# A change to a kernel

A Trainium2 kernel in raw Bass. Each change is traced through the code before it is run; then its result is given, and at the end why.

## The inputs

From the reference program:

~~~python
kernel_name = 'mk_adj_preln_d1_adj_r2_d31cf9'
_drawn_inputs = setup_inputs
def setup_inputs(seed: int=0):
    np.random.seed(seed)
    _w = jnp.asarray
    def _rec_inputs():
        import jax
        import jax.numpy as jnp
        _gk = jax.random.key(seed)
        x = 7.22e-05 + 1 * jax.random.normal(jax.random.fold_in(_gk, 1), (32, 256, 512), jnp.float32)
        _w = (1.0 + jnp.arange(256, dtype=jnp.float32)) ** (-0.5)
        _w = _w / _w.mean()
        _pij = jnp.clip(0.03125 * _w[:, None] * _w[None, :], 0.0, 1.0)
        _a = jax.random.uniform(jax.random.fold_in(_gk, 2), (32, 256, 256)) < _pij
        _a = jnp.logical_or(_a, jnp.swapaxes(_a, -1, -2))
        _a = jnp.logical_or(_a, jnp.eye(256, dtype=bool))
        _af = _a.astype(jnp.float32)
        _af = _af * jax.random.uniform(jax.random.fold_in(_gk, 3), (32, 256, 256), jnp.float32, 0.05, 4.42607)
        adj = _af
        return (x, adj)
    x, adj = _rec_inputs()
    def _L0_gnn_setup():
        import jax, jax.numpy as jnp
        import numpy as np
        NUM_HEADS = 16
        key = jax.random.key(seed)
        ks = jax.random.split(key, 7)
        B, N, D = (16, 256, 512)
        return {'x': jax.random.normal(ks[0], (B, N, D), dtype=jnp.float32), 'spatial_encoding': jax.random.normal(ks[1], (B, N, N), dtype=jnp.float32), 'edge_encoding': jax.random.normal(ks[2], (B, N, N), dtype=jnp.float32), 'Wq': jax.random.normal(ks[3], (D, D), dtype=jnp.float32) * D ** (-0.5), 'Wk': jax.random.normal(ks[4], (D, D), dtype=jnp.float32) * D ** (-0.5), 'Wv': jax.random.normal(ks[5], (D, D), dtype=jnp.float32) * D ** (-0.5), 'Wo': jax.random.normal(ks[6], (D, D), dtype=jnp.float32) * D ** (-0.5)}
    _L0_gnn_all = _L0_gnn_setup()
    _L0_gnn_in = {k: v for k, v in _L0_gnn_all.items() if k in ('Wq', 'Wk', 'Wv', 'Wo')}
    del _L0_gnn_all
    return {'x': x, 'adj': adj, 'L0_gnn_Wq': _L0_gnn_in['Wq'], 'L0_gnn_Wk': _L0_gnn_in['Wk'], 'L0_gnn_Wv': _L0_gnn_in['Wv'], 'L0_gnn_Wo': _L0_gnn_in['Wo']}
def setup_inputs(seed=0):
    import zlib
    import numpy as np
    out = dict(_drawn_inputs(seed))
    spreads = {}
    factors = {'L0_gnn_Wq': 2.92, 'L0_gnn_Wk': 2.868}
    for name, (base, spread) in spreads.items():
        noise = np.random.default_rng([zlib.crc32(name.encode()), seed]).standard_normal(out[name].shape)
        drawn = base * np.exp(spread * noise) if base else spread * noise
        out[name] = jnp.asarray(drawn.astype(out[name].dtype))
    for name, factor in factors.items():
        out[name] = (out[name] * factor).astype(out[name].dtype)
    return out
~~~

## The kernel

This version passes the check below. Parts that the changes do not touch are left out, as marked.

~~~python
from contextlib import ExitStack
import concourse.bass as bass
from concourse import mybir
ALU = mybir.AluOpType
ACT = mybir.ActivationFunctionType
AX_X = mybir.AxisListType.X
F32 = mybir.dt.float32
F32R = mybir.dt.float32r
F16 = mybir.dt.float16
I32 = mybir.dt.int32
P = 128
HEADS = 16
EPS = 1e-5
GREATEST = 3.4e38
EXPONENT = 0x7F800000
LEAST_SCALE = 2.0 ** -100
W_TOP, SUM_TOP, H_TOP = 2.0 ** 14, 2.0 ** 15, 2.0 ** 9
PRODUCTS = {"qk": 24, "v": 12, "y": 12, "h": 4, "o": 4}
JOBS = {
# ... lines 20 to 49 stand in the diff
                if j[4] == PRODUCTS[j[0]]]
    return [(kind, n, d - 1) for kind, n, d, _, end in JOBS[HEADS - 1]
            if end == PRODUCTS[kind] and not (first and d < 1)]
def attention_block(nc, x, adj, wq, wk, wv, wo_t, out):
    B, N, D = x.shape
    NT = N // P
    KT = D // P
    HD = D // HEADS
    G = P // HD
    HALF = D // 2
    HH = HEADS // 2
# ... lines 61 to 63 left out
    QUADS = HEADS // 4
    UNTOP = 1.0 / (W_TOP * H_TOP)
    V_UNTOP = 1.0 / (2.0 * SUM_TOP)
    HALF_SCALE = 0.5 * float(D) ** -0.5
    STACKED = 16 * 3
# ... lines 69 to 72 left out
    with ExitStack() as ctx:
        def sb(name, shape, dt=F32):
            return ctx.enter_context(nc.sbuf_tensor(name, shape, dt))
        def psum(name):
            return ctx.enter_context(nc.psum_tensor(name, [P, 512], F32))
        def sem(name):
            return ctx.enter_context(nc.semaphore(name))
# ... lines 80 to 86 stand in the diff
        x_in = sb("x_in", [P, NT, D])
        x_res = sb("x_res", [P, NT, D])
        h = sb("h", [P, NT, D])
        y = sb("y", [P, NT, D])
# ... lines 91 to 103 left out
        mask = sb("mask", [P, 4 * NT])
        factor = sb("factor", [P, 4 * NT])
        o_raw = [sb(f"o_raw{i}", [P, 2, 2 * NT, VW - 1]) for i in range(2)]
        probs = [sb(f"probs{i}", [P, NT, N]) for i in range(2)]
# ... lines 108 to 118 stand in the diff
        var_eps = sb("var_eps", [P, NT])
        minus_mean = sb("minus_mean", [P, NT])
        minus_half = sb("minus_half", [P, NT])
        rstd = sb("rstd", [P, NT])
        ident = sb("ident", [P, P])
        s_ps = [psum(f"s_ps{i}") for i in range(3)]
        pT_ps = [psum(f"pT_ps{i}") for i in range(2)]
        o_ps = psum("o_ps")
        job_ps = [psum(f"job_ps{i}") for i in range(2)] + [s_ps[0], pT_ps[1]]
        turn_ps = [pT_ps, s_ps[0:2], [s_ps[2], o_ps]]
        TURN_BANKS = [0, 1, 2, 1, 0, 2]
        w_loaded = [[sem(f"w_loaded{i}_{half}") for half in range(2)] for i in range(3)]
        wo_loaded = [sem(f"wo_loaded{half}") for half in range(2)]
        w_extent, w_sum, w_scales = sem("w_extent"), sem("w_sum"), sem("w_scales")
        w_clamped, w_floored = sem("w_clamped"), sem("w_floored")
        first_scaled, w_scaled, w_turned = sem("first_scaled"), sem("w_scaled"), sem("w_turned")
        first_high, first_split = sem("first_high"), sem("first_split")
        w_high, w_split = sem("w_high"), sem("w_split")
        q_scales = sem("q_scales")
        wo_high, wo_split = sem("wo_high"), sem("wo_split")
        ident_zero, constants = sem("ident_zero"), sem("constants")
        x_loaded, adj_loaded, res_loaded = sem("x_loaded"), sem("adj_loaded"), sem("res_loaded")
        adj_copied = sem("adj_copied")
        stats_done, moments = sem("stats_done"), sem("moments")
        mean_turned, eps_added = sem("mean_turned"), sem("eps_added")
        rstd_ready, h_ready = sem("rstd_ready"), sem("h_ready")
        h_high, h_split = sem("h_high"), sem("h_split")
        h_turned = [sem(f"h_turned{t}") for t in range(NT)]
# ... lines 147 to 154 stand in the diff
        pv_done, folded1 = sem("pv_done"), sem("folded1")
        folded2 = sem("folded2")
        some_ready, rcp_ready = sem("some_ready"), sem("rcp_ready")
        masked, factor_ready, o_ready = sem("masked"), sem("factor_ready"), sem("o_ready")
        o_added = sem("o_added")
        o_copied, y_ready = sem("o_copied"), sem("y_ready")
        last_turned, last_high, last_taken = sem("last_turned"), sem("last_high"), sem("last_taken")
        last_added, last_o, last_ended, last_y = sem("last_added"), sem("last_o"), sem("last_ended"), sem("last_y")
        stored = [sem(f"stored{i}") for i in range(NT)]
        went_on = {e: sem(f"went_on_{e}") for e in ("dve", "pool", "sp")}
        block = ctx.enter_context(nc.Block())
        def settled(engine, name):
            engine.sem_inc(went_on[name], 1)
        def weight_waits(engine, i, half):
            engine.wait_ge(w_split, TURNS.index((i, half)) - 1)
        def bank(kind, n, b):
            if kind == "h":
                return 1 - n
            if isinstance(b, int) and (kind, n, b) == ("y", 1, B - 1):
                return 1 - BANK[kind, n]
            if isinstance(b, int) and (kind, n, b) in OTHER_BANK:
                return 1 - BANK[kind, n]
            if isinstance(b, int) and (kind, n, b) == ("v", 0, 0):
                return 3
            return BANK[kind, n]
        def count(kind, n, b):
# ... lines 181 to 188 stand in the diff
                sp.wait_ge(taken["qk"], count("qk", 2 * half + 1, b))
                settled(sp, "sp")
                if not first:
                    sp.wait_ge(scores_ready, head_no(b, 0) + (HH * (half + 1) - HEADS))
                    settled(sp, "sp")
                for j in range(G):
# ... lines 195 to 210 stand in the diff
                if not first:
                    sp.wait_ge(ended["qk"], count("qk", 0, b - 1))
# ... lines 213 to 218 stand in the diff
                sp.dma_start(x_in[:, :, :], x_d[b]).then_inc(x_loaded, 16)
            def load_adj(b):
                sp.wait_ge(adj_copied, b)
                settled(sp, "sp")
                sp.dma_start(adj_in[:, :, :], adj_d[b]).then_inc(adj_loaded, 16)
            sp.dma_start(x_in[:, :, :], x_d[0]).then_inc(x_loaded, 16)
# ... lines 225 to 228 left out
            sp.dma_start(adj_in[:, :, :], adj_d[0]).then_inc(adj_loaded, 16)
            load_tokens(1)
            for half in range(2):
                sp.dma_start(wo_in[half][:, :, :],
                             wo_t.rearrange("(k p) n -> p k n", p=P)[:, 2 * half:2 * half + 2, :]
                             ).then_inc(wo_loaded[half], 16)
            sp.dma_start(x_res[:, :, :], x_d[0]).then_inc(res_loaded, 16)
# ... lines 236 to 239 left out
            def body(b, odd, first, last):
# ... lines 241 to 243 left out
                if not (first or last):
                    turn_tokens(b + 1, 1, 1 - odd, False)
                if not (first or last):
                    load_adj(b + 1)
# ... lines 248 to 262 stand in the diff
                sp.dma_start(out_d[b, :, t, :], y[:, t, :]).then_inc(stored[t], 16)
            body(0, 0, True, False)
            with sp.Fori(1, B - 3, 2) as b:
# ... lines 266 to 270 left out
            for t in range(NT):
                sp.wait_ge(last_y, t + 1)
                sp.dma_start(out_d[B - 1, :, t, :], y[:, t, :]).then_inc(stored[t], 16)
            for t in range(NT):
                sp.wait_ge(stored[t], 16 * B)
        @block.tensor
        def _(pe):
            last_in = {}
            def begin(kind, n, d, b):
                i = bank(kind, n, b + d)
                if i in last_in:
                    was, m, e = last_in[i]
                    pe.wait_ge(taken[was], count(was, m, b + e))
                last_in[i] = (kind, n, d)
            def product(dst, lhs, rhs, start, stop):
                terms = [(k, a, c) for k in range(KT) for a, c in ((0, 0), (0, 1), (1, 0))]
                for i in range(max(start, 0), min(stop, len(terms))):
# ... lines 288 to 294 stand in the diff
                if start == 0:
                    begin(kind, n, d, b)
                if kind == "h":
# ... lines 298 to 302 left out
                elif kind == "qk":
                    half = PRODUCTS["qk"] // 2
                    early = isinstance(b, int) and b + d == 0
                    if n == 0 and start == 0:
                        if early:
                            pe.wait_ge(taken["h"], 1)
# ... lines 309 to 324 left out
                elif kind == "o":
                    if start == 0:
                        pe.wait_ge(o_ready, (b + d) * QUADS + 2 * (n + 1))
                    for k, t in [divmod(i, NT) for i in range(start, stop)]:
                        end = nc.tensor.transpose(ps[:, k * N + t * P:k * N + (t + 1) * P],
                                                  o[:, t, (2 * n + k) * P:(2 * n + k + 1) * P], ident[:, :])
                else:
                    half = PRODUCTS["y"] // 2
# ... lines 333 to 342 stand in the diff
            def scores(b, hh, early=False):
# ... lines 344 to 350 stand in the diff
                for t in range(NT):
                    end = nc.tensor.matmul(s_ps[SCORE_BANK[hh]][:, t * N:(t + 1) * N], stack[:, 0, t * P:(t + 1) * P],
                                           stack[:, 1, :], start=True, stop=True)
                end.then_inc(scores_ready, 1)
            def transpose_probs(b, hh, early):
# ... lines 356 to 358 left out
                elif hh == 1:
                    pe.wait_ge(taken["v"], count("v", 0, 0))
# ... lines 361 to 365 left out
            def values(b, hh, early):
                if hh % HH == 0:
                    pe.wait_ge(taken["v"], count("v", 2 * (hh // HH) + 1, b))
# ... lines 369 to 371 left out
                for t in range(NT):
                    q = (hh % 2) * NT + t
                    ps = o_ps[:, q * P:(q + 1) * P]
# ... lines 375 to 414 left out
            weight_waits(pe, WK, 1)
# ... lines 416 to 418 left out
            weight_waits(pe, WV, 0)
            job("v", 0, 0, 0, 12, 0)
            weight_waits(pe, WV, 1)
            scores(0, 2, True)
            job("v", 1, 0, 0, 12, 0)
            def body(b, odd, first, last):
                for hh in range(HEADS):
                    transpose_probs(b, hh, first and hh < 2)
                    if hh + AHEAD < HEADS:
# ... lines 428 to 433 stand in the diff
                        elif not first:
# ... lines 435 to 440 stand in the diff
                body(b, b % 2, b == 0, b == B - 1)
            def last_turn(k):
                if k == 2:
                    pe.wait_ge(o_ready, (B - 1) * QUADS + 3)
# ... lines 445 to 450 left out
            def last_product(n, start, stop):
                if start == 0:
                    begin("y", n, -1, B)
                    pe.wait_ge(taken["o"], count("o", 0, B - 1))
                elif start == 6:
# ... lines 456 to 462 stand in the diff
            last_turn(2)
            last_product(0, 0, 6)
            for hh in range(HEADS - 2, HEADS):
                values(B - 1, hh, False)
# ... lines 467 to 473 left out
        def _(act):
            def scale_first_weight():
                act.wait_ge(w_scales, 1)
                for k in range(2):
                    end = nc.scalar.activation(w_in[WQ][:, k, :], w_in[WQ][:, k, :], ACT.Copy,
                                               scale=w_scale[:, WQ, UNSCALE, k:k + 1])
# ... lines 480 to 489 left out
            def high_weight(i, half):
                at = TURNS.index((i, half))
                act.wait_ge(w_turned, at + 1)
                for j in range(2):
                    end = nc.scalar.activation(w_hi[i][:, 2 * j:2 * j + 2, half * HALF:(half + 1) * HALF],
                                               turn_ps[TURN_BANKS[at]][j][:, :].rearrange("p (k n) -> p k n", k=2), ACT.Copy)
                    if at < 2:
                        end.then_inc(first_high, 1)
# ... lines 498 to 504 stand in the diff
                if kind == "y" and not (isinstance(b, int) and b == 0):
                    act.wait_ge(stored[n], b * 16)
                act.wait_ge(ended[kind], count(kind, n, b))
                if kind == "h":
                    nc.scalar.activation(hT[0][:, :, 2 * n:2 * n + 2, :].rearrange("p t k c -> p t (k c)"),
                                         ps[:, :].rearrange("p (t c) -> p t c", t=NT),
                                         ACT.Relu).then_inc(high["h"], 1)
                elif kind == "qk":
                    nc.scalar.activation(qk_parts[:, n // 2, 1, n % 2, :], ps[:, 0:N], ACT.Copy,
                                         scale=q_scale[:, n:n + 1])
                    nc.scalar.activation(qk_parts[:, n // 2, 2, n % 2, :], ps[:, N:2 * N], ACT.Copy,
                                         scale=UNTOP).then_inc(high["qk"], 1)
                elif kind == "v":
                    t, half = n % NT, n // NT
                    if not early:
                        act.wait_ge(pv_done, head_no(b, 0) + (HH * (half + 1) - HEADS))
                    nc.scalar.activation(v_parts[:, t, half * HH:(half + 1) * HH, 0:HD],
# ... lines 522 to 531 stand in the diff
                    act.wait_ge(o_ready, b * QUADS + (pair // 2 - 1))
                nc.scalar.activation(o_raw[pair // 2 % 2][:, pair % 2, :, :],
                                     o_ps[:, :].rearrange("p (q c) -> p q c", c=P)[:, :, 0:LOW + HD],
                                     ACT.Copy).then_inc(o_copied, 1)
            def exponentials(b, hh, early):
# ... lines 537 to 539 left out
                for t in range(NT):
                    end = nc.scalar.activation(probs[hh % 2][:, t, :], minus[hh // 2 % 2][:, hh % 2, t, :], ACT.Exp,
                                               bias=bounds[:, hh // 2 % 4, 2 * (hh % 2) + t, BOUND:BOUND + 1],
                                               scale=-1.0)
# ... lines 544 to 581 left out
            def body(b, first, nearly, last):
                for hh in range(HEADS):
# ... lines 584 to 594 left out
                    elif not last:
                        exponentials(b + 1, 0, False)
                    for kind, n, d in ended_before(hh, first, last):
# ... lines 598 to 605 stand in the diff
                    if hh == HEADS - 3 and first:
# ... lines 607 to 614 stand in the diff
            body(B - 2, False, True, False)
# ... lines 616 to 623 stand in the diff
                dve.wait_ge(x_loaded, (b + 1) * 16)
                for t in tiles:
                    end = nc.vector.bn_stats(stats[:, t, :], x_in[:, t, :])
                end.then_inc(stats_done, 1)
            def moments_of(b, steps):
                dve.wait_ge(stats_done, steps)
                settled(dve, "dve")
                for t in range(NT):
                    end = nc.vector.bn_aggr(mean_var[:, t, :], stats[:, t, :])
                end.then_inc(moments, 1)
            def weight_extent(i, half):
                part = slice(2 * half, 2 * half + 2)
                dve.wait_ge(w_loaded[i][half], 16)
                nc.vector.tensor_reduce(w_scale[:, i, EXTENT, part], w_in[i][:, part, :], AX_X, ALU.max,
                                        apply_absolute_value=True).then_inc(w_extent, 1)
# ... lines 639 to 676 left out
            def take(kind, n, b):
                if kind == "y":
                    return
                ps = job_ps[bank(kind, n, b)]
                dve.wait_ge(high[kind], count(kind, n, b))
                if kind == "h":
                    low = hT[0][:, :, KT + 2 * n:KT + 2 * n + 2, :].rearrange("p t k c -> p t (k c)")
                    nc.vector.scalar_tensor_tensor(low, ps[:, :].rearrange("p (t c) -> p t c", t=NT), 0.0,
                                                   hT[0][:, :, 2 * n:2 * n + 2, :].rearrange("p t k c -> p t (k c)"),
                                                   ALU.max, ALU.subtract).then_inc(taken["h"], 1)
                elif kind == "qk":
# ... lines 688 to 690 left out
                    nc.vector.scalar_tensor_tensor(parts[:, 3, :], ps[:, N:2 * N], UNTOP,
                                                   parts[:, 2, :].bitcast(F32),
                                                   ALU.mult, ALU.subtract).then_inc(taken["qk"], 1)
                elif kind == "v":
                    t, half = n % NT, n // NT
                    part = v_parts[:, t, half * HH:(half + 1) * HH, :]
                    nc.vector.scalar_tensor_tensor(part[:, :, LOW:LOW + HD],
# ... lines 698 to 705 stand in the diff
                                               ALU.max, ALU.subtract).then_inc(h_split, 1)
            def shift(b, hh, early, fresh=False):
                pair = hh // 2
                if hh % 2 == 0 and not early:
                    dve.wait_ge(folded1, b * PAIRS + (pair - 1))
                    if hh % 4 == 0 and not fresh:
                        dve.wait_ge(some_ready, b * QUADS + (pair // 2 - 1))
# ... lines 713 to 727 left out
            def any_nonzero(b, quad, early=False, only=None):
                dve.wait_ge(folded2, b * PAIRS + 2 * (quad + 1))
                if not early:
                    dve.wait_ge(factor_ready, b * QUADS + (quad - 1))
                nc.vector.tensor_reduce(some[quad % 2][:, :], bounds[:, 2 * (quad % 2):2 * (quad % 2) + 2, :, :].rearrange(
                    "p r q c -> p (r q) c"), AX_X, ALU.max, apply_absolute_value=True).then_inc(some_ready, 1)
# ... lines 734 to 741 left out
            tokens_stats(0, range(NT))
            moments_of(0, 1)
            weight_extent(WQ, 0)
# ... lines 745 to 757 stand in the diff
            tokens_stats(1, range(NT))
            moments_of(1, 2)
            weight_scales(WV, 0)
            weight_scales(WV, 1)
            take("qk", 1, 0)
            dve.wait_ge(w_scales, 4)
# ... lines 764 to 772 left out
            def body(b, first, nearly, last):
                for hh in range(HEADS):
# ... lines 775 to 778 left out
                    if hh % 4 == 1 and not (first and hh == 1):
                        any_nonzero(*((b, hh // 4 - 1) if hh > 1 else (b - 1, QUADS - 1)), first and hh < 12)
                    for kind, n, d in ended_before(hh, first, last):
# ... lines 782 to 794 stand in the diff
                        low_tokens(1, hh - 1)
            body(0, True, False, False)
            with dve.Fori(1, B - 2) as b:
                body(b, False, False, False)
            body(B - 2, False, True, False)
# ... lines 800 to 807 stand in the diff
                sums = o_ps[:, :].rearrange("p (q c) -> p q c", c=P)
                any_nonzero(B - 1, quad, True, only=0)
                nc.vector.tensor_tensor(raw[:, 0, :, 0:HD], raw[:, 0, :, 0:HD], raw[:, 0, :, LOW:LOW + HD], ALU.add
                                        ).then_inc(last_added, 1)
                dve.wait_ge(pv_done, B * HEADS)
                nc.vector.reciprocal(row_scale[quad % 2][:, 2 * NT:], sums[:, :, ONES]).then_inc(rcp_ready, 1)
# ... lines 814 to 817 left out
                dve.wait_ge(rcp_ready, B * QUADS + 1)
                dve.wait_ge(o_ready, (B - 1) * QUADS + quad)
                nc.vector.scalar_tensor_tensor(factor[:, :], some[quad % 2][:, :], 0.0, row_scale[quad % 2][:, :],
                                               ALU.not_equal, ALU.mult).then_inc(last_added, 1)
                dve.wait_ge(last_added, 4)
                col = 4 * quad * HD
                nc.vector.tensor_tensor(
                    o[:, :, col:col + 4 * HD].rearrange("p t (h d) -> p h t d", h=4),
                    raw[:, :, :, 0:HD].rearrange("p r (h t) d -> p (r h) t d", h=2),
                    factor[:, :].rearrange("p (h t) -> p h t", h=4).unsqueeze(3).to_broadcast([P, 4, NT, HD]),
                    ALU.mult).then_inc(last_o, 1)
            def last_residual(t):
                if t == 0:
# ... lines 831 to 838 stand in the diff
            for t in range(NT):
                last_residual(t)
        @block.gpsimd
        def _(pool):
            nc.gpsimd.memset(ident[:, :], 0.0).then_inc(ident_zero, 1)
# ... lines 844 to 848 left out
            def normalise(b, first):
# ... lines 850 to 853 left out
                nc.gpsimd.tensor_scalar(var_eps[:, :], mean_var[:, :, 1], EPS, H_TOP ** -2, ALU.add,
                                        ALU.mult).then_inc(eps_added, 1)
# ... lines 856 to 868 left out
            def divide(b, quad):
                pool.wait_ge(some_ready, b * QUADS + (quad + 1))
# ... lines 871 to 873 left out
                pool.wait_ge(masked, b * QUADS + (quad + 1))
                pool.wait_ge(rcp_ready, b * QUADS + (quad + 1))
# ... lines 876 to 878 left out
                nc.gpsimd.tensor_tensor(raw[:, :, :, 0:HD], raw[:, :, :, 0:HD], raw[:, :, :, LOW:LOW + HD],
                                        ALU.add).then_inc(o_added, 1)
                pool.wait_ge(factor_ready, b * QUADS + (quad + 1))
                pool.wait_ge(o_added, b * QUADS + (quad + 1))
                col = 4 * quad * HD
                nc.gpsimd.tensor_tensor(
                    o[:, :, col:col + 4 * HD].rearrange("p t (h d) -> p h t d", h=4),
# ... lines 886 to 891 stand in the diff
                pool.wait_ge(taken["y"], count("y", t, b))
                nc.gpsimd.tensor_tensor(y[:, t, :], y[:, t, :], x_res[:, t, :], ALU.add).then_inc(y_ready, 1)
            def fold(b, pair, early):
# ... lines 895 to 897 left out
                nc.gpsimd.tensor_tensor(f1[:, :, :], src[:, :, 0:N // 2], src[:, :, N // 2:N],
                                        ALU.add).then_inc(folded1, 1)
                pool.wait_ge(folded1, b * PAIRS + (pair + 1))
                if not early:
                    pool.wait_ge(some_ready, b * QUADS + (pair // 2 - 1))
                nc.gpsimd.tensor_tensor(f2, f1[:, :, 0:N // 4], f1[:, :, N // 4:N // 2],
# ... lines 904 to 911 stand in the diff
                    end = nc.gpsimd.tensor_scalar(w_in[i][:, k, :], w_in[i][:, k, :],
                                                  w_scale[:, i, UNSCALE, k:k + 1], 1.0, ALU.mult, ALU.mult)
                end.then_inc(w_scaled, 1)
            def scale_out_weight(half):
                pool.wait_ge(wo_loaded[half], 16)
                for k in range(2):
                    row = wo_in[half][:, k, :]
                    end = nc.gpsimd.tensor_scalar(row, row, w_scale[:, WV, SCALE, 2 * half + k:2 * half + k + 1],
                                                  2.0 * SUM_TOP / H_TOP, ALU.mult, ALU.mult)
                end.then_inc(o_scaled, 1)
# ... lines 922 to 928 left out
            def body(b, first, nearly, last):
                for hh in range(HEADS):
                    if hh % 2 == 1:
# ... lines 932 to 935 left out
                        if hh in (5, 9, 13):
                            divide(b, hh // 4 - 1)
                        elif hh == 1 and not first:
# ... lines 939 to 946 stand in the diff
            body(0, True, False, False)
            with pool.Fori(1, B - 2) as b:
                body(b, False, False, False)
            body(B - 2, False, True, False)
# ... lines 951 to 972 left out
~~~

## The check

Each version is built for the chip and then run in the instruction-level simulator with its race detector on. The run must end, and the outputs must be finite and agree with the reference within bounds. A version can fail by a data race, a semaphore race, a deadlock, NaN or inf, wrong values, a read of memory that it has not written, or a refusal by the build. The simulator fills memory that was never written with NaN and refuses most reads of bytes that still belong to an earlier tile. The race detector takes semaphore waits and drains, with what follows from them, as order. Queue order serves between TensorE's matmuls and transposes, except in the row-tile case below; on another engine it does not order a compute instruction's write after an earlier compute instruction's read, whatever the distance. It also counts as data races, when nothing orders them, two engines on one PSUM bank and 32-partition quadrant, reads included; two matmuls from different row tiles of one tiling mode into one bank and quadrant; and two Pool instructions in which different Q7 cores both read or both write the same 16 partitions, the cores being counted from each operand's start partition. A wait on an engine's compute instruction covers its earlier compute instructions. Most reads of SBUF or PSUM bytes last written under another tensor's name are refused, padding included.

## Change 1, to the kernel above

~~~diff
--- before.py
+++ after.py
@@ -20,30 +20,33 @@
     0: [("qk", 3, 0, 0, 12)],
     1: [("qk", 3, 0, 12, 24), ("v", 2, 0, 0, 2)],
     2: [("v", 2, 0, 2, 12), ("v", 3, 0, 0, 3)],
-    3: [("v", 3, 0, 3, 12), ("o", 1, -1, 0, 4)],
-    4: [("y", 0, -1, 0, 6)],
-    5: [("y", 0, -1, 6, 12)],
-    6: [("qk", 0, 1, 0, 12)],
-    7: [("qk", 0, 1, 12, 24)],
-    8: [("qk", 1, 1, 0, 12)],
-    9: [("qk", 1, 1, 12, 24)],
+    3: [("v", 3, 0, 3, 12)],
+    4: [("qk", 0, 1, 0, 12)],
+    5: [("qk", 0, 1, 12, 24)],
+    6: [("qk", 1, 1, 0, 12)],
+    7: [("qk", 1, 1, 12, 24)],
+    8: [("y", 0, -1, 0, 6)],
+    9: [("y", 0, -1, 6, 12)],
     10: [("qk", 2, 1, 0, 12)],
     11: [("qk", 2, 1, 12, 24)],
     12: [("y", 1, -1, 0, 6)],
-    13: [("y", 1, -1, 6, 12), ("o", 0, 0, 0, 4)],
+    13: [("y", 1, -1, 6, 12)],
     14: [("v", 0, 1, 0, 12)],
     15: [("v", 1, 1, 0, 12)],
 }
+FIRST_JOBS = {**JOBS, 4: [], 5: [], 6: JOBS[4], 7: JOBS[5], 8: JOBS[6], 9: JOBS[7], 12: [], 13: []}
+LAST_JOBS = {**{hh: [j for j in JOBS[hh] if j[2] < 1] for hh in JOBS}, 13: JOBS[13] + [("o", 0, 0, 0, 4)]}
 ORDER = [j[:2] for hh in range(HEADS) for j in JOBS[hh] if j[3] == 0]
 BANK = {job: i % 2 for i, job in enumerate(ORDER)}
-OTHER_BANK = [("v", 1, 0), ("qk", 3, 0), ("v", 2, 0), ("v", 3, 0)]
-PER_BATCH = {"h": 2, "qk": 4, "v": 4, "o": 2, "y": 2}
+BANK["o", 0] = 0
+OTHER_BANK = [("qk", 2, 0), ("qk", 2, 1), ("v", 1, 0), ("qk", 3, 0), ("v", 2, 0), ("v", 3, 0)]
+PER_BATCH = {"h": 2, "qk": 4, "v": 4, "o": 0, "y": 2}
 AHEAD = 3
 SCORE_BANK = [hh % 3 for hh in range(HEADS - 1)] + [1]
 def bank_before(hh):
     return next(n for n in range(1, HEADS) if SCORE_BANK[hh - n] == SCORE_BANK[hh])
 def jobs_at(hh, first, last):
-    return [j for j in JOBS[hh] if not (first and j[2] < 0) and not (last and j[2] > 0)]
+    return (FIRST_JOBS if first else LAST_JOBS if last else JOBS)[hh]
 def ended_before(hh, first, last):
     if hh:
         return [j[:3] for j in jobs_at(hh - 1, first, last)
@@ -80,7 +83,7 @@
         WQ, WK, WV = range(3)
         w_hi = [sb(f"w_hi{i}", [P, KT, D], F16) for i in range(3)]
         w_lo = [sb(f"w_lo{i}", [P, KT, D], F16) for i in range(3)]
-        wo_hi, wo_lo = sb("wo_hi", [P, KT, D], F32R), sb("wo_lo", [P, KT, D], F32R)
+        wo_hi, wo_lo = sb("wo_hi", [P, KT, D], F16), sb("wo_lo", [P, KT, D], F16)
         w_in = [sb(f"w_in{i}", [P, KT, D]) for i in range(3)]
         TURNS = [(WQ, 0), (WK, 0), (WQ, 1), (WK, 1), (WV, 0), (WV, 1)]
         SUMMED = [(WQ, 1), (WV, 0), (WV, 1)]
@@ -108,11 +111,14 @@
         pT_hi = [sb(f"pT_hi{i}", [P, NT, N], F16) for i in range(4)]
         pT_lo = [sb(f"pT_lo{i}", [P, NT, N], F16) for i in range(4)]
         o = sb("o", [P, NT, D])
-        oT_hi = sb("oT_hi", [P, KT, N], F32R)
-        oT_lo = sb("oT_lo", [P, KT, N], F32R)
+        o_parts = sb("o_parts", [P, 2, NT, 2, HALF], F16)
+        oT = [sb(f"oT{n}", [P, NT, 2, 2, P], F16) for n in range(2)]
         w_scale = sb("w_scale", [P, 3, 3, KT])
         EXTENT, SCALE, UNSCALE = range(3)
         q_scale = sb("q_scale", [P, KT])
+        wo_extent = sb("wo_extent", [P, KT])
+        wo_top = sb("wo_top", [P, 1])
+        wo_scale, wo_unscale = sb("wo_scale", [P, 1]), sb("wo_unscale", [P, 1])
         wo_in = [sb(f"wo_in{half}", [P, 2, D]) for half in range(2)]
         stats = sb("stats", [P, NT, 6])
         mean_var = sb("mean_var", [P, NT, 2])
@@ -147,8 +153,10 @@
         ended = {k: sem(f"ended_{k}") for k in PER_BATCH}
         high = {k: sem(f"high_{k}") for k in PER_BATCH if k != "y"}
         taken = {k: sem(f"taken_{k}") for k in PER_BATCH}
-        o_scaled = sem("o_scaled")
-        stacked = [sem(f"stacked{j}") for j in range(G)]
+        o_scaled, o_high, o_split = sem("o_scaled"), sem("o_high"), sem("o_split")
+        o_turned = [sem(f"o_turned{n}") for n in range(2)]
+        wo_steps, wo_turned, wo_leveled = sem("wo_steps"), sem("wo_turned"), sem("wo_leveled")
+        stacked = [[sem(f"stacked{half}_{j}") for j in range(G)] for half in range(2)]
         late_stacked = [sem(f"late_stacked{j}") for j in range(G)]
         scores_ready, shifted, exp_done = sem("scores_ready"), sem("shifted"), sem("exp_done")
         pT_ready, pT_high, pT_split = sem("pT_ready"), sem("pT_high"), sem("pT_split")
@@ -181,8 +189,6 @@
             return b * PER_BATCH[kind] + (n + 1)
         def head_no(b, hh):
             return b * HEADS + hh
-        def stack_count(half, b):
-            return b * (2 * STACKED) + STACKED * (half + 1)
         @block.sync
         def _(sp):
             def stack(half, b, first):
@@ -195,16 +201,18 @@
                     for r, pair in enumerate((slice(1, 3), slice(0, 3, 2), slice(1, 4, 2))):
                         sp.dma_start(qk_stack[HD * r:HD * (r + 1), half, j, :, :, :].bitcast(F32),
                                      qk_parts[HD * j:HD * (j + 1), half, pair, :, :].bitcast(F32)
-                                     ).then_inc(stacked[j], 16)
+                                     ).then_inc(stacked[half][j], 16)
                     if first and j == 0:
                         turn_tokens(1, 1, 1, True)
+                    if half == 1 and j == 1 and not first:
+                        turn_outputs(b - 1, 1)
             def first_stack(n):
                 sp.wait_ge(taken["qk"], count("qk", n, 0))
                 for j in range(G):
                     for r, pair in enumerate((slice(1, 3), slice(0, 3, 2), slice(1, 4, 2))):
                         sp.dma_start(qk_stack[HD * r:HD * (r + 1), 0, j, :, n, :].bitcast(F32),
                                      qk_parts[HD * j:HD * (j + 1), 0, pair, n, :].bitcast(F32)
-                                     ).then_inc((stacked, late_stacked)[n][j], 16)
+                                     ).then_inc((stacked[0], late_stacked)[n][j], 16)
             def turn_tokens(b, t, odd, first):
                 sp.wait_ge(h_split, (b - 1) * NT + (t + 1))
                 settled(sp, "sp")
@@ -213,6 +221,12 @@
                     settled(sp, "sp")
                 sp.dma_start_transpose(hT[odd][:, t, :, :], h_parts[:, t, :, :].rearrange("p a d -> p (a d)")
                                        ).then_inc(h_turned[t], 16)
+            def turn_outputs(b, n):
+                sp.wait_ge(o_split, b * 2 + (n + 1))
+                settled(sp, "sp")
+                sp.dma_start_transpose(oT[n][:, :, :, :, :].rearrange("p t a k c -> p (t a k) c"),
+                                       o_parts[:, n, :, :, :].rearrange("p t a d -> p (t a d)")
+                                       ).then_inc(o_turned[n], 16)
             def load_tokens(b):
                 sp.wait_ge(h_ready, b)
                 settled(sp, "sp")
@@ -248,15 +262,16 @@
                 stack(1, b, first)
                 if first:
                     load_adj(1)
-                if not first:
-                    store(b - 1, 0)
                 if not last:
                     stack(0, b + 1, False)
                 if not ends:
                     turn_tokens(b + 2, 0, odd, False)
                 if not first:
+                    store(b - 1, 0)
                     store(b - 1, 1)
                     sp.dma_start(x_res[:, :, :], x_d[b]).then_inc(res_loaded, 16)
+                if not last:
+                    turn_outputs(b, 0)
             def store(b, t):
                 sp.wait_ge(y_ready, b * NT + (t + 1))
                 settled(sp, "sp")
@@ -288,7 +303,6 @@
                     k, a, c = terms[i]
                     end = nc.tensor.matmul(dst, lhs[a](k), rhs[c](k), start=i == 0, stop=i == len(terms) - 1)
                 return end
-            oT = (oT_hi, oT_lo)
             def job(kind, n, d, start, stop, b, odd=0):
                 tokens = hT[(odd + d) % 2]
                 ps = job_ps[bank(kind, n, b + d)]
@@ -333,10 +347,10 @@
                     if (n, start, b + d) == (0, 0, 0):
                         pe.wait_ge(wo_split, KT)
                     if n == 0 and start == 0:
-                        pe.wait_ge(taken["o"], count("o", 0, b + d))
+                        pe.wait_ge(o_turned[0], (b + d + 1) * 16)
                     if n == 0 and start <= half < stop:
-                        pe.wait_ge(taken["o"], count("o", 1, b + d))
-                    end = product(ps[:, :], [lambda k, v=v: v[:, k, n * P:(n + 1) * P] for v in oT],
+                        pe.wait_ge(o_turned[1], (b + d + 1) * 16)
+                    end = product(ps[:, :], [lambda k, a=a: oT[k // 2][:, n, a, k % 2, :] for a in range(2)],
                                   [lambda k, w=w: w[:, k, :] for w in (wo_hi, wo_lo)], start, stop)
                 if stop == PRODUCTS[kind]:
                     end.then_inc(ended[kind], 1)
@@ -344,7 +358,7 @@
                 if isinstance(b, int) and b == 0 and G <= hh < HH:
                     pe.wait_ge(late_stacked[hh % G], STACKED)
                 elif hh % HH < G:
-                    pe.wait_ge(stacked[hh % G], stack_count(hh // HH, b))
+                    pe.wait_ge(stacked[hh // HH][hh % G], (b + 1) * STACKED)
                 if not early:
                     pe.wait_ge(shifted, head_no(b, hh) + (1 - bank_before(hh)))
                 stack = qk_stack[:, hh // HH, hh % G, :, hh % HH // G, :]
@@ -428,6 +442,8 @@
                         scores(b, hh + AHEAD)
                     elif not last:
                         scores(b + 1, hh + AHEAD - HEADS)
+                    if first and hh == 8:
+                        pe.wait_ge(wo_steps, 5)
                     for was in range(hh - 2, hh) if hh % 2 == 0 else ():
                         if was >= 0:
                             values(b, was, first and was < 2)
@@ -435,6 +451,11 @@
                             values(b - 1, HEADS + was, False)
                     for kind, n, d, start, stop in jobs_at(hh, first, last):
                         job(kind, n, d, start, stop, b, odd)
+                    if first and hh == 5:
+                        pe.wait_ge(wo_steps, 4)
+                        pe.wait_ge(taken["v"], count("v", 2, 0))
+                        nc.tensor.transpose(job_ps[0][:, 0:P], wo_top[:, 0:1].to_broadcast([P, P]), ident[:, :]
+                                            ).then_inc(wo_turned, 1)
                 for i, (kind, n, d) in last_in.items():
                     last_in[i] = (kind, n, d - 1)
             for b in range(B):
@@ -456,7 +477,7 @@
                     pe.wait_ge(last_taken, 1)
                 else:
                     pe.wait_ge(last_taken, 2)
-                end = product(job_ps[bank("y", n, B - 1)][:, :], [lambda k, v=v: v[:, k, n * P:(n + 1) * P] for v in oT],
+                end = product(job_ps[bank("y", n, B - 1)][:, :], [lambda k, a=a: oT[k // 2][:, n, a, k % 2, :] for a in range(2)],
                               [lambda k, w=w: w[:, k, :] for w in (wo_hi, wo_lo)], start, stop)
                 if stop == 12:
                     end.then_inc(last_ended, 1)
@@ -498,7 +519,7 @@
                 if at >= 2:
                     end.then_inc(w_high, 1)
             def high_out_weight(k):
-                act.wait_ge(o_scaled, k // 2 + 1)
+                act.wait_ge(wo_leveled, k + 1)
                 nc.scalar.activation(wo_hi[:, k, :], wo_in[k // 2][:, k % 2, :], ACT.Copy).then_inc(wo_high, 1)
             def take(kind, n, b, early=False):
                 ps = job_ps[bank(kind, n, b)]
@@ -522,10 +543,17 @@
                                          ps[:, 0:HALF].rearrange("p (h d) -> p h d", d=HD), ACT.Copy,
                                          scale=V_UNTOP).then_inc(high["v"], 1)
                 elif kind == "o":
-                    nc.scalar.activation(oT_hi[:, 2 * n:2 * n + 2, :], ps[:, :].rearrange("p (k n) -> p k n", k=2),
-                                         ACT.Copy).then_inc(high["o"], 1)
+                    for t in range(NT):
+                        end = nc.scalar.activation(oT[0][:, t, 0, :, :],
+                                                   ps[:, :].rearrange("p (k n) -> p k n", k=2)[:, :, t * P:(t + 1) * P],
+                                                   ACT.Copy)
+                    end.then_inc(high["o"], 1)
                 else:
-                    nc.scalar.activation(y[:, n, :], ps[:, :], ACT.Copy).then_inc(taken["y"], 1)
+                    nc.scalar.activation(y[:, n, :], ps[:, :], ACT.Copy, scale=wo_scale[:, 0:1]).then_inc(taken["y"], 1)
+            def high_outputs(b, n):
+                act.wait_ge(o_ready, b * QUADS + 2 * (n + 1))
+                nc.scalar.activation(o_parts[:, n, :, 0, :], o[:, :, n * HALF:(n + 1) * HALF], ACT.Copy
+                                     ).then_inc(o_high, 1)
             def copy_outputs(b, pair, early):
                 act.wait_ge(pv_done, head_no(b, 2 * pair + 2))
                 if not early:
@@ -598,8 +626,8 @@
                         if (kind, n) in (("v", 3), ("y", 1)):
                             continue
                         take(kind, n, b + d, first and (kind, d) in (("v", 0), ("qk", 0)))
-                    if first and 6 <= hh < 6 + KT:
-                        high_out_weight(hh - 6)
+                    if first and 10 <= hh < 10 + KT:
+                        high_out_weight(hh - 10)
                     if hh == HEADS - 3 and not (first or last):
                         copy_adj(b + 1)
                     high_probs(b, hh, first and hh < 4)
@@ -607,8 +635,12 @@
                         copy_adj(b + 1)
                     if first and hh == 0:
                         split_tokens(1, True)
-                    if not (nearly or last) and hh == 10:
+                    if not first and hh == 3:
+                        high_outputs(b - 1, 1)
+                    if not (nearly or last) and hh == 11:
                         split_tokens(b + 2, False)
+                    if not last and hh == 14:
+                        high_outputs(b, 0)
             body(0, True, False, False)
             with act.Fori(1, B - 2) as b:
                 body(b, False, False, False)
@@ -616,8 +648,9 @@
             body(B - 1, False, False, True)
             for k in range(2, KT):
                 act.wait_ge(last_turned, k - 1)
-                nc.scalar.activation(oT_hi[:, k, :], s_ps[0][:, (k % 2) * N:(k % 2 + 1) * N], ACT.Copy
-                                     ).then_inc(last_high, 1)
+                nc.scalar.activation(oT[1][:, :, 0, k % 2, :],
+                                     s_ps[0][:, (k % 2) * N:(k % 2 + 1) * N].rearrange("p (t c) -> p t c", t=NT),
+                                     ACT.Copy).then_inc(last_high, 1)
         @block.vector
         def _(dve):
             def tokens_stats(b, tiles):
@@ -698,8 +731,33 @@
                                                    ps[:, 0:HALF].rearrange("p (h d) -> p h d", d=HD), V_UNTOP,
                                                    part[:, :, 0:HD], ALU.mult, ALU.subtract).then_inc(taken["v"], 1)
                 elif kind == "o":
-                    nc.vector.tensor_tensor(oT_lo[:, 2 * n:2 * n + 2, :], ps[:, :].rearrange("p (k n) -> p k n", k=2),
-                                            oT_hi[:, 2 * n:2 * n + 2, :].bitcast(F32), ALU.subtract).then_inc(taken["o"], 1)
+                    for t in range(NT):
+                        end = nc.vector.tensor_tensor(oT[0][:, t, 1, :, :],
+                                                      ps[:, :].rearrange("p (k n) -> p k n", k=2)[:, :, t * P:(t + 1) * P],
+                                                      oT[0][:, t, 0, :, :], ALU.subtract)
+                    end.then_inc(taken["o"], 1)
+            def out_weight_extent(half):
+                dve.wait_ge(wo_loaded[half], 16)
+                nc.vector.tensor_reduce(wo_extent[:, 2 * half:2 * half + 2], wo_in[half][:, :, :], AX_X, ALU.max,
+                                        apply_absolute_value=True).then_inc(wo_steps, 1)
+            def out_weight_top():
+                dve.wait_ge(wo_steps, 2)
+                dve.wait_ge(w_scales, len(TURNS))
+                nc.vector.tensor_tensor(wo_extent[:, :], wo_extent[:, :], w_scale[:, WV, SCALE, :], ALU.mult
+                                        ).then_inc(wo_steps, 1)
+                dve.wait_ge(wo_steps, 3)
+                nc.vector.tensor_reduce(wo_top[:, :], wo_extent[:, :], AX_X, ALU.max).then_inc(wo_steps, 1)
+            def out_weight_scale():
+                dve.wait_ge(wo_turned, 1)
+                nc.vector.tensor_reduce(wo_unscale[:, :], job_ps[0][:, 0:P], AX_X, ALU.max).then_inc(wo_steps, 1)
+                dve.wait_ge(wo_steps, 5)
+                nc.vector.tensor_scalar(wo_unscale[:, :], wo_unscale[:, :], LEAST_SCALE, 2.0 * SUM_TOP / H_TOP / W_TOP, ALU.max, ALU.mult
+                                        ).then_inc(wo_steps, 1)
+                dve.wait_ge(wo_steps, 6)
+                nc.vector.tensor_scalar(wo_scale[:, :].bitcast(I32), wo_unscale[:, :].bitcast(I32),
+                                        EXPONENT, None, ALU.bitwise_and).then_inc(wo_steps, 1)
+                dve.wait_ge(wo_steps, 7)
+                nc.vector.reciprocal(wo_unscale[:, :], wo_scale[:, :]).then_inc(wo_steps, 1)
             def low_tokens(b, t):
                 dve.wait_ge(h_high, b)
                 nc.vector.scalar_tensor_tensor(h_parts[:, t, 1, :], h[:, t, :], 0.0, h_parts[:, t, 0, :],
@@ -745,13 +803,14 @@
             weight_scales(WQ, 0)
             weight_extent(WK, 0)
             weight_scales(WK, 0)
+            weight_extent(WK, 1)
             low_weight(WQ, 0)
             for n in range(2):
                 take("h", n, 0)
             low_weight(WK, 0)
             dve.wait_ge(w_scales, 2)
             query_scales(0)
-            weight_extent(WK, 1)
+            out_weight_extent(0)
             weight_scales(WQ, 1)
             weight_scales(WK, 1)
             take("qk", 0, 0)
@@ -782,13 +841,16 @@
                         take(kind, n, b + d)
                     low_probs(b, hh, first and hh < 2)
                     if not (nearly or last):
-                        if hh == 3:
-                            tokens_stats(b + 2, range(0, 1))
-                        if hh == 6:
-                            tokens_stats(b + 2, range(1, NT))
-                            moments_of(b + 2, 2 * (b + 2))
-                        if hh == 11:
+                        if hh == 7:
+                            tokens_stats(b + 2, range(NT))
+                            moments_of(b + 2, b + 3)
+                        if hh == 14:
                             low_tokens(b + 2, 0)
+                    if first and hh == 4:
+                        out_weight_extent(1)
+                        out_weight_top()
+                    if first and hh == 6:
+                        out_weight_scale()
                     if not (first or last) and hh == 0:
                         low_tokens(b + 1, 1)
                     if first and hh in (1, 2):
@@ -800,8 +862,9 @@
             body(B - 1, False, False, True)
             def last_low(k):
                 dve.wait_ge(last_high, k - 1)
-                nc.vector.tensor_tensor(oT_lo[:, k, :], s_ps[0][:, (k % 2) * N:(k % 2 + 1) * N],
-                                        oT_hi[:, k, :].bitcast(F32), ALU.subtract).then_inc(last_taken, 1)
+                nc.vector.tensor_tensor(oT[1][:, :, 1, k % 2, :],
+                                        s_ps[0][:, (k % 2) * N:(k % 2 + 1) * N].rearrange("p (t c) -> p t c", t=NT),
+                                        oT[1][:, :, 0, k % 2, :], ALU.subtract).then_inc(last_taken, 1)
             def last_outputs():
                 quad = QUADS - 1
                 raw = o_raw[quad % 2]
@@ -831,8 +894,8 @@
                     dve.wait_ge(res_loaded, B * 16)
                 dve.wait_ge(stored[t], (B - 1) * 16)
                 dve.wait_ge(last_ended, t + 1)
-                nc.vector.tensor_tensor(y[:, t, :], job_ps[bank("y", t, B - 1)][:, :], x_res[:, t, :], ALU.add
-                                        ).then_inc(last_y, 1)
+                nc.vector.scalar_tensor_tensor(y[:, t, :], job_ps[bank("y", t, B - 1)][:, :], wo_scale[:, 0:1],
+                                               x_res[:, t, :], ALU.mult, ALU.add).then_inc(last_y, 1)
             last_low(2)
             last_outputs()
             last_low(3)
@@ -886,6 +949,11 @@
                     raw[:, :, :, 0:HD].rearrange("p r (h t) d -> p (r h) t d", h=2),
                     factor[:, :].rearrange("p (h t) -> p h t", h=4).unsqueeze(3).to_broadcast([P, 4, NT, HD]),
                     ALU.mult).then_inc(o_ready, 1)
+            def low_outputs(b, n):
+                pool.wait_ge(o_high, b * 2 + (n + 1))
+                settled(pool, "pool")
+                nc.gpsimd.tensor_tensor(o_parts[:, n, :, 1, :], o[:, :, n * HALF:(n + 1) * HALF], o_parts[:, n, :, 0, :],
+                                        ALU.subtract).then_inc(o_split, 1)
             def residual(b, t):
                 if t == 0:
                     pool.wait_ge(res_loaded, (b + 1) * 16)
@@ -904,8 +972,13 @@
                                         ALU.add).then_inc(folded2, 1)
             def low_out_weight(k):
                 pool.wait_ge(wo_high, k + 1)
-                nc.gpsimd.tensor_tensor(wo_lo[:, k, :], wo_in[k // 2][:, k % 2, :], wo_hi[:, k, :].bitcast(F32),
+                nc.gpsimd.tensor_tensor(wo_lo[:, k, :], wo_in[k // 2][:, k % 2, :], wo_hi[:, k, :],
                                         ALU.subtract).then_inc(wo_split, 1)
+            def level_out_weight():
+                pool.wait_ge(wo_steps, 8)
+                for k in range(KT):
+                    row = wo_in[k // 2][:, k % 2, :]
+                    nc.gpsimd.tensor_scalar(row, row, wo_unscale[:, 0:1], 1.0, ALU.mult, ALU.mult).then_inc(wo_leveled, 1)
             def scale_weight(i, half):
                 pool.wait_ge(w_scales, TURNS.index((i, half)) + 1)
                 for k in range(2 * half, 2 * half + 2):
@@ -939,8 +1012,14 @@
                             divide(b - 1, QUADS - 1)
                     if not (nearly or last) and hh == 7:
                         normalise(b + 2, False)
-                    if first and hh in (7, 9, 11, 13):
-                        low_out_weight((hh - 7) // 2)
+                    if first and hh == 8:
+                        level_out_weight()
+                    if first and hh in (11, 12, 13, 14):
+                        low_out_weight(hh - 11)
+                    if not first and hh == 3:
+                        low_outputs(b - 1, 1)
+                    if not last and hh == 15:
+                        low_outputs(b, 0)
                     for kind, n, d in ended_before(hh, first, last):
                         if kind == "y":
                             residual(b + d, n)
~~~

### Trace

1. Hunks in order.
   - JOBS is reordered and "o" leaves the steady schedule. FIRST_JOBS and LAST_JOBS appear, and banks and PER_BATCH["o"] change.
   - wo_hi/wo_lo become F16. o_parts, oT[2], wo_extent, wo_top, wo_scale and wo_unscale replace oT_hi/oT_lo.
   - Semaphores o_high, o_split, o_turned, wo_steps, wo_turned and wo_leveled are added. stacked is split by half.
   - SP gains turn_outputs and moves store(b-1, 0).
   - PE's y waits on o_turned, and PE gains a transpose of wo_top.
   - ACT takes y with scale, adds high_outputs, and moves high_out_weight and split_tokens.
   - DVE adds the out_weight steps, merges the statistics and scales the last residual.
   - Pool adds low_outputs and level_out_weight.

2. Banks. ORDER is qk3, v2, v3, qk0, qk1, y0, qk2, y1, v0, v1, so the banks are 0,1,0,1,0,1,0,1,0,1.
   - Body 0: qk3→1, v2→0, v3→1, qk0(1)→1, qk1(1)→0, qk2(1)→1 by OTHER_BANK, v0→0, v1→1. Body 1 then begins with qk3→0.
   - Is (qk,2,1) ever asked for with a register b? Only body(0) reaches batch 1 with d=1, and there b+d is the int 1. All engines agree.
   - Last body: o0→0, y0(B-1)→1, y1(B-1)→0. `begin` waits for the previous taker in each case. count("o",0,B-1) is 1, and taken["o"] rises once.

3. The added PE transpose. It writes job_ps[0] at hh 5.
   - Its last occupant is v2(0), and PE waits taken["v"] ≥ 3. The bank stays free through hh 6 and 7 (qk0 uses bank 1).
   - qk1 starts at hh 8, after `pe.wait_ge(wo_steps, 5)`, which is the DVE reduce that reads the bank. No collision follows.
   - out[i,j] = wo_top[j], so the X maximum is the global one on every partition.

4. wo_steps. 1 and 2 are the extents, 3 the product, 4 the top, 5 the global maximum, 6 the floor, 7 the mask, 8 the reciprocal.
   - PE waits 4 and 5, DVE waits 2, 3, 5, 6 and 7, and Pool waits 8, each on one producer in order.
   - DVE hh 4 → PE hh 5 → DVE hh 6 → Pool hh 8 → ACT hh 10..13 → Pool hh 11..14 → PE y in body 1. No cycle appears.
   - In-place steps on wo_unscale have waits between them.

5. Does out_weight_extent meet the in-place scale_out_weight on wo_in?
   - scale_out_weight needs w_scale[WV], written by later DVE calls than extent(0), so half 0 depends on the w_scales wait.
   - extent(1) runs at DVE hh 4. The calls of scale_out_weight are in left-out lines, so the order for half 1 is not decided by printed text.
   - If they stand in Pool's prelude, the folds that DVE waits on come after them, which orders the read. The extent then carries an additional small factor. The maximum comes from half 0, whose distribution is the same, and any power of two cancels against wo_scale. A leveled value near 2·2^14 stays below the fp16 limit even with a modest excess.
   - level_out_weight also follows through folded → DVE → wo_steps 8. This stays as a risk.

6. oT layout. o_parts[:, n] flattens to 1024 columns as (t a d), d = k·128+c, and lands in eight 128-blocks (t a k). PE reads oT[k//2][:, n, a, k%2, :], which is token tile n and channel block k. The 2-byte dtype and SP issue meet the Trainium skill's DMA transpose conditions, and both transposing users share the SP stream.

7. oT overwrite. turn_outputs(b, 0) follows store(b-1, 1) on SP, whose y_ready wait implies both y products of b-1 ended. turn_outputs(b-1, 1), in stack(1, b), follows the stores of b-2 made in body b-1. At the end ACT writes oT[0] after ended["o"], which is behind y1(B-2) on PE. oT[1] waits last_turned.

8. o_parts overwrite. high_outputs(b, 0) at ACT hh 14 follows take y0(b-1) at hh 10. PE had waited o_turned[0] and, for k=2, o_turned[1] ≥ 16b. For high_outputs(b, 1), the same y0(b-1) wait covers the prior DMA.

9. o overwrite. low_outputs(b-1, 0) reads o on Pool at hh 15, and divide(b, 0) writes it at hh 5. Is a Pool read followed by a Pool write without order? The folds between them contain `pool.wait_ge(folded1, ...)` on a later Pool instruction, which covers the read. The ACT read is covered by o_high. Half 1 is read at hh 3 and written at hh 13, with folds between.

10. SP progress.
    - stack(1, b) pauses after j=1 for low_outputs(b-1, 1), Pool hh 3. Heads 8 and 9 are already stacked, and head 10 is first needed at PE hh 7.
    - turn_tokens(b+2, 0) waits for DVE hh 14, after ACT splits at hh 11. The delayed stores are first needed in the next body.
    - turn_outputs(b, 0) waits for Pool hh 15. No earlier instruction depends on that.

11. Counts.
    - stacked[half][j] gains 3·16 = 48 per batch and is awaited at (b+1)·48. Batch 0 has 48 from first_stack(0), and late_stacked has 48.
    - qk_parts: qk0(b+1) is taken at hh 6 while all stack(0, b) pieces were awaited by heads 0 to 3. In body 0, late pieces are awaited by hh 4, before the take at hh 8.
    - stats_done: 2 in the prelude, then b+3 in body b, as awaited.
    - DVE at hh 7 produces the moments that Pool hh 7 needs, and Pool's fold comes before normalise.

12. Reads of wo_scale by ACT follow ended["y"] → wo_split → wo_steps 8. Net SBUF falls: wo parts lose 8192 bytes per partition and the o parts break even. The last residual uses one PSUM tensor input, which is legal. o is bounded by fp16 v values, so its high part fits F16.

13. WK extent moves earlier in the same DVE queue. It still precedes its scales, and its own load wait travels with it.

14. No printed line yields a certain fault. The riskiest new access is the extent(1) read of wo_in against the in-place scaling, closed only if Pool's left-out call precedes the folds. Among fully printed ones it is divide over low_outputs' read, closed by the folded1 wait. The forecast is a pass, with a race on wo_in as the leading alternative.

Verdict before the run: it passes the check (chance of passing: 70 in 100).

### Result

The version passed the check.

## Why change 1 passed

A near version failed with a semaphore race:

~~~text
SemaphoreRace: SP (I-228) increments semaphore 164:stacked3 from 192 to 208 and is not ordered after PE (I-1411)'s wait for it >= 192, which can be met by SP (I-204) (incremented it to 160), SP (I-205) (incremented it to 176), SP (I-206) (incremented it to 192) and also by SP (I-205) (incremented it to 176), SP (I-206) (incremented it to 192) and this update: on hardware the wait may pass after either.
~~~

From that version to this one:

~~~diff
--- before.py
+++ after.py
@@ -157,5 +157,5 @@
         o_turned = [sem(f"o_turned{n}") for n in range(2)]
         wo_steps, wo_turned, wo_leveled = sem("wo_steps"), sem("wo_turned"), sem("wo_leveled")
-        stacked = [sem(f"stacked{j}") for j in range(G)]
+        stacked = [[sem(f"stacked{half}_{j}") for j in range(G)] for half in range(2)]
         late_stacked = [sem(f"late_stacked{j}") for j in range(G)]
         scores_ready, shifted, exp_done = sem("scores_ready"), sem("shifted"), sem("exp_done")
@@ -190,6 +190,4 @@
         def head_no(b, hh):
             return b * HEADS + hh
-        def stack_count(half, b):
-            return b * (2 * STACKED) + STACKED * (half + 1)
         @block.sync
         def _(sp):
@@ -204,5 +202,5 @@
                         sp.dma_start(qk_stack[HD * r:HD * (r + 1), half, j, :, :, :].bitcast(F32),
                                      qk_parts[HD * j:HD * (j + 1), half, pair, :, :].bitcast(F32)
-                                     ).then_inc(stacked[j], 16)
+                                     ).then_inc(stacked[half][j], 16)
                     if first and j == 0:
                         turn_tokens(1, 1, 1, True)
@@ -215,5 +213,5 @@
                         sp.dma_start(qk_stack[HD * r:HD * (r + 1), 0, j, :, n, :].bitcast(F32),
                                      qk_parts[HD * j:HD * (j + 1), 0, pair, n, :].bitcast(F32)
-                                     ).then_inc((stacked, late_stacked)[n][j], 16)
+                                     ).then_inc((stacked[0], late_stacked)[n][j], 16)
             def turn_tokens(b, t, odd, first):
                 sp.wait_ge(h_split, (b - 1) * NT + (t + 1))
@@ -361,5 +359,5 @@
                     pe.wait_ge(late_stacked[hh % G], STACKED)
                 elif hh % HH < G:
-                    pe.wait_ge(stacked[hh % G], stack_count(hh // HH, b))
+                    pe.wait_ge(stacked[hh // HH][hh % G], (b + 1) * STACKED)
                 if not early:
                     pe.wait_ge(shifted, head_no(b, hh) + (1 - bank_before(hh)))
~~~

The change moves `("qk", 1, 1, 12, 24)` from head 9 to head 7. `stack(0, b + 1)` waits for that product's take and for `scores_ready` at 16b + 8, so for heads 0 to 7 only. With `AHEAD = 3`, PE issues head 10 before the job at head 7, and head 11 only at head 8. SP may therefore start the next half-0 stack before PE's wait for head 11.

The near version counted both halves on `stacked[j]`, awaited at `b * (2 * STACKED) + STACKED * (half + 1)`. For batch 1, half 1, that is 96 + 96 = 192. The message shows SP taking `stacked3` from 192 to 208, unordered after PE's wait for 192; likely this is `stack(0, 2)` with j = 3 against head 11. Before the change the product ended at head 9, behind head 12's scores, so head 11's wait was already past.

`stacked[half][j]` keeps the halves apart. The next increment of `stacked[1][3]` is in `stack(1, b + 1)`, which waits for all 16 heads of batch b. That of `stacked[0][3]` waits for 16b + 8, past head 3. The message faults a later increment that is not ordered after the wait; one ordered after the increments that the wait counted would be safe too.

On a chip. No chip run of this version is shown, and a pass in the simulator leaves that open.

The trace in hindsight. The pass was foreseen, but its narrowest place was not traced. Step 11 recounts "3·16 = 48 per batch" correctly and checks the targets, yet never asks whether PE's wait precedes the next increment; step 10 looks at progress only. Step 5 rested on the left-out calls of `scale_out_weight` and guessed "an additional small factor"; the printed constant alone is 2.0 * 2^15 / 2^9 = 128, times a `w_scale` whose formula is left out. The pass settles that the checker finds the `wo_in` read and scaling ordered and the values within bounds; which comes first stays unprinted. It also settles the SP waits of step 10 and the Pool overwrite of `o` in step 9.

To carry over. When a schedule change moves a product whose take gates DMAs, check for each semaphore those DMAs raise that the next increment is still ordered after every earlier wait on it, or after the increments that such a wait counts, not only that the counts match.
